# A change to a kernel

A Trainium2 kernel in Tile for eight cores. Each change is traced through the code before it is run; then its result is given, and at the end why.

## The inputs

From the reference program:

~~~python
kernel_name = 'mk_prb_d1_jaxref_r8_9b9305'
~~~

The reference program's inputs, by name, type and shape, before any split over the cores:

~~~text
L0_attn_X: bfloat16 [2, 1024, 256]
L0_attn_W_in: bfloat16 [768, 256]
L0_attn_b_in: bfloat16 [768]
L0_attn_W_out: bfloat16 [256, 256]
L0_attn_b_out: bfloat16 [256]
L0_ffn_gate_w: bfloat16 [64, 256]
L0_ffn_gate_up_proj: bfloat16 [64, 256, 192]
L0_ffn_down_proj: bfloat16 [64, 96, 256]
L0_ffn_shared_gate_w: bfloat16 [192, 256]
L0_ffn_shared_up_w: bfloat16 [192, 256]
L0_ffn_shared_down_w: bfloat16 [256, 192]
~~~

## The kernel

This version passes the check below.

~~~python
import numpy as np
import ml_dtypes
from concourse import mybir
import concourse.bass as bass
from concourse.ap import dram_disjoint_views
from concourse.masks import make_identity
from concourse.kernels.custom_comms.mesh import tile_mesh_allgather_device, tile_mesh_alltoall_device
G = [list(range(8))]
ALL = ("core_a", "core_b", "hbm")
F32 = mybir.dt.float32
BF = mybir.dt.bfloat16
F16 = mybir.dt.float16
U32 = mybir.dt.uint32
OP = mybir.AluOpType
AF = mybir.ActivationFunctionType
def input_shard_spec():
    return {
        "L0_attn_X": (None, ALL, None),
        "L0_ffn_gate_up_proj": (ALL, None, None),
        "L0_ffn_down_proj": (ALL, None, None),
    }
def _constants():
    bf = ml_dtypes.bfloat16
    p = np.arange(128)
    upper = np.concatenate([(p[:, None] <= p[None, :]).astype(np.float32), np.zeros((128, 1), np.float32)], 1)
    kk, e = p // 8, p % 8
    c = np.arange(64)
    cm = np.where(e[:, None, None] == np.arange(8)[None, :, None], c[None, None, :], -1).reshape(128, 512).astype(np.float32)
    kcol = (128.0 * kk - 4096.0)[:, None]
    slot = (128 - p % 64)[:, None]
    own = (np.arange(8)[None, None, :] == 2 * np.arange(4)[None, :, None] + (p // 64)[:, None, None]).reshape(128, 32)
    packed = np.concatenate([upper, cm, kcol, slot, own], 1).astype(bf)
    inv = 1.0 / 10000.0 ** (np.arange(0, 128, 2, dtype=np.float32) / np.float32(128))
    fr = np.arange(1024, dtype=np.float32)[:, None] * inv[None, :].astype(np.float32)
    fr = np.repeat(fr, 2, axis=1)
    sgn = np.where(np.arange(128) % 2 == 0, -1.0, 1.0)
    rope = np.stack([np.cos(fr), np.sin(fr) * sgn], 1).astype(bf)
    return packed, rope
def kernel(tc, ins, outs):
    nc = tc.nc
    packed_np, rope_np = _constants()
    packed_d = nc.inline_tensor(packed_np, name="k_packed")
    rope_d = nc.inline_tensor(rope_np, name="k_rope")
    xn_d = nc.dram_tensor("xn_all", [2048, 264], BF)
    with tc.manual_schedule(engines={mybir.EngineType.PE, mybir.EngineType.Activation, mybir.EngineType.DVE, mybir.EngineType.SP}), \
         tc.sbuf_pool(name="sb", bufs=1) as sb, tc.sbuf_pool(name="wk", bufs=2) as wk, \
         tc.psum_pool(name="pbase", bufs=1) as pbase, tc.psum_pool(name="pr", bufs=3) as pr, tc.psum_pool(name="pmm", bufs=2) as pmm:
        _body(tc, nc, ins, outs, packed_d, rope_d, xn_d, sb, wk, pbase, pr, pmm)
def _body(tc, nc, ins, outs, packed_d, rope_d, xn_d, sb, wk, pbase, pr, pmm):
    V, A, P, T, SP = nc.vector, nc.scalar, nc.gpsimd, nc.tensor, nc.sync
    def load(shape, src, name):
        t = sb.tile(shape, BF, name=name)
        SP.dma_start(out=t[:], in_=src)
        return t
    def rt(shape, dt, name):
        return pr.tile(shape, dt, name=name, tag="r")
    ident = sb.tile([128, 128], BF, name="ident")
    make_identity(nc, ident[:])
    x = load([128, 2, 256], ins["L0_attn_X"][:].rearrange("j p d -> p j d"), "x")
    gw = load([64, 256], ins["L0_ffn_gate_w"][:], "gw")
    win = load([128, 6, 256], ins["L0_attn_W_in"][:].rearrange("(m p) d -> p m d", p=128), "win")
    kp = load([128, 675], packed_d[:], "kp")
    sgw = [load([96, 2, 256], ins[f"L0_ffn_shared_{n}_w"][:].rearrange("(m p) d -> p m d", p=96), f"s{n}") for n in ("gate", "up")]
    b_in = ins["L0_attn_b_in"]
    wout = load([128, 2, 256], ins["L0_attn_W_out"][:].rearrange("(m p) d -> p m d", p=128), "wout")
    sdw = load([128, 2, 192], ins["L0_ffn_shared_down_w"][:].rearrange("(p m) d -> p m d", p=128), "sdw")
    bqk = load([128, 512], b_in[0:512].partition_broadcast(128), "bqk")
    bout = sb.tile([128, 256], BF, name="bout")
    bv = load([128, 2], b_in[512:768].rearrange("(c p) -> p c", p=128), "bv")
    pid = SP.partition_id()
    rope = sb.tile([128, 2, 128], BF, name="rope")
    gup = sb.tile([128, 8, 2, 192], BF, name="gup")
    dwn = sb.tile([96, 8, 256], BF, name="dwn")
    gup_in = ins["L0_ffn_gate_up_proj"][:].rearrange("e (p c) i -> p e (c i)", p=128)
    dwn_in = ins["L0_ffn_down_proj"][:].rearrange("e i h -> i e h")
    upper, cm, kcol, slot = kp[:, 0:129], kp[:, 129:641], kp[:, 641:642], kp[:, 642:643]
    own = kp[:, 643:675].rearrange("p (g e) -> p g e", g=4)
    half = sb.tile([128, 2], F32, name="half")
    P.memset(half[:], -0.5)
    mpad = sb.tile([128, 1 + 16, 8], BF, name="mpad")
    P.memset(mpad[:, 0:1, :], 0.0)
    wa = sb.tile([128, 2 + 16, 8], BF, name="wa")
    P.memset(wa[:, 0:2, :], 0.0)
    wb = sb.tile([128, 13 + 16, 8], BF, name="wb")
    P.memset(wb[:, 0:13, :], 0.0)
    iot = sb.tile([128, 2, 1024], F16, name="iot")
    pieces = [(0, 64), (64, 32), (96, 32)]
    def iota(j, after=None):
        for a, n in ((0, 64), (64, 32)):
            i = P.iota(iot[:, j, 8 * a:8 * a + 512].rearrange("p (s q t) -> p s q t", s=64 // n, q=8), [[n, 64 // n], [128, 8], [1, n]],
                   base=1024 * j + a, channel_multiplier=0, allow_small_or_imprecise_dtypes=True)
            if after is not None:
                behind(i, after)
    iota(0)
    fin = [sb.tile([128, 8, 256], BF, name=f"fin{j}") for j in range(2)]
    ones = sb.tile([128, 129], BF, name="ones")
    V.memset(ones[:], 1.0)
    warm = sb.tile([1, 1], F32, name="warm")
    V.memset(warm[:], 0.0)
    A.activation(warm[:], warm[:], AF.Exp)
    c128 = sb.tile([128, 1], F32, name="c128")
    V.memset(c128[:], 128.0)
    xg = sb.tile([128, 4, 264], BF, name="xg")
    V.memset(xg[:], 0.0)
    cs = sb.tile([128, 1], F32, name="cs")
    def late_load(out, in_, behind):
        l = SP.dma_start(out=out, in_=in_)
        tc.add_manual_dep(l.ins, behind.ins.name, mybir.DependencyInfo(mybir.DependencyClass.Sync, mybir.DependencyReason.DATA),
                          reason="expert weights behind the exchanges")
    def gup_load(a, b, behind):
        late_load(gup[:, a:b].rearrange("p e c i -> p e (c i)"), gup_in[:, a:b], behind)
    cw = sb.tile([128, 129], BF, name="cw")
    wps = pbase.tile([128, 128], F32, name="wps", tag="base")
    def keep_warm(n):
        for _ in range(n):
            T.matmul(wps[:], lhsT=ones[:, 0:128], rhs=ones[:, 0:128], start=True, stop=True)
    keep_warm(18)
    tx = rt([128, 2, 2, 128], BF, "tx")
    tg_ = rt([128, 2, 64], BF, "tgw")
    for j in range(2):
        for c in range(2):
            T.transpose(tx[:, j, c, :], x[:, j, c * 128:(c + 1) * 128], ident[:])
    for c in range(2):
        T.transpose(tg_[:, c, :], gw[:, c * 128:(c + 1) * 128], ident[0:64, 0:64])
    xT = sb.tile([128, 2, 2, 128], BF, name="xT")
    A.copy(xT[:], tx[:])
    st = sb.tile([128, 2, 6], F32, name="st")
    mv = sb.tile([128, 2, 2], F32, name="mv")
    V.bn_stats(st[:, 0, :], x[:, 0, :])
    V.bn_stats(st[:, 1, :], x[:, 1, :])
    gwT = sb.tile([128, 2, 64], BF, name="gwT")
    V.tensor_copy(gwT[:], tg_[:])
    V.bn_aggr(mv[:, 0, :], st[:, 0, :])
    V.bn_aggr(mv[:, 1, :], st[:, 1, :])
    ve = sb.tile([128, 2], F32, name="ve")
    V.tensor_scalar_add(ve[:], mv[:, :, 1], 1e-5)
    rstd = sb.tile([128, 2], F32, name="rstd")
    P.tensor_tensor(rstd[:], ve[:], half[:], op=OP.pow)
    nmean = sb.tile([128, 2], F32, name="nmean")
    V.tensor_scalar_mul(nmean[:], mv[:, :, 0], -1.0)
    csum_ps = pmm.tile([128, 64], F32, name="csum", tag="m")
    for c in range(2):
        T.matmul(csum_ps[:], lhsT=ones[:, 0:128], rhs=gwT[:, c, :], start=(c == 0), stop=(c == 1))
    nmr = sb.tile([128, 1], F32, name="nmr")
    P.tensor_tensor(nmr[:], nmean[:, 0:1], rstd[:, 0:1], op=OP.mult)
    csum = sb.tile([128, 64], F32, name="csum_sb")
    A.copy(csum[:], csum_ps[:])
    lg_ps = pmm.tile([128, 2, 64], F32, name="lg", tag="t")
    lg = sb.tile([128, 2, 64], F32, name="lg_sb")
    for j in range(2):
        for c in range(2):
            T.matmul(lg_ps[:, j, :], lhsT=xT[:, j, c, :], rhs=gwT[:, c, :], start=(c == 0), stop=(c == 1))
    for j in range(2):
        V.scalar_tensor_tensor(lg[:, j, :], csum[:], nmean[:, j:j + 1], lg_ps[:, j, :], op0=OP.mult, op1=OP.add)
    m8 = sb.tile([128, 2, 8], F32, name="m8")
    sndm = sb.tile([128, 8, 2, 8], BF, name="sndm")
    sndw = sb.tile([128, 2, 8, 8], BF, name="sndw")
    for j in range(2):
        V.max(m8[:, j, :], lg[:, j, :])
    V.tensor_tensor(sndm[:].rearrange("p s j e -> p j s e"), lg[:].rearrange("p j (s e) -> p j s e", s=8),
                    m8[:, :, 5:6].rearrange("p j (o u) -> p j o u", o=1).to_broadcast([128, 2, 8, 8]), op=OP.is_ge)
    tile_mesh_alltoall_device(tc, mpad[:, 1:17, :].rearrange("p (j r) e -> p j r e", j=2), sndm[:],
                              "R p S j e -> S p j R e", replica_groups=G, stream="m")
    mark = tc.keep_in_program_order(P.nop())
    xn = sb.tile([128, 2, 256], BF, name="xn")
    A.activation(xn[:, 0, :], x[:, 0, :], AF.Identity, bias=nmr[:, 0:1], scale=rstd[:, 0:1])
    nb = sb.tile([128, 2], F32, name="nb")
    zs = sb.tile([128, 2], F32, name="zs")
    rz = sb.tile([128, 2], F32, name="rz")
    ex = sb.tile([128, 2, 64], F32, name="ex")
    V.scalar_tensor_tensor(nb[:], m8[:, :, 0], -1.0, rstd[:], op0=OP.mult, op1=OP.mult)
    for j in range(2):
        A.activation(ex[:, j, :], lg[:, j, :], AF.Exp, bias=nb[:, j:j + 1], scale=rstd[:, j:j + 1], accum_out=zs[:, j:j + 1])
    V.tensor_scalar(xn[:, 1, :], x[:, 1, :], mv[:, 1, 0:1], rstd[:, 1:2], op0=OP.subtract, op1=OP.mult)
    V.tensor_copy(cs[:], slot)
    V.tensor_copy(cw[:, 128:129], kcol)
    keep_warm(5)
    winT = sb.tile([128, 2, 768], BF, name="winT")
    twin = []
    for c in range(2):
        twin.append(rt([128, 768], BF, "twin"))
        for m in range(6):
            T.transpose(twin[c][:, m * 128:(m + 1) * 128], win[:, m, c * 128:(c + 1) * 128], ident[:])
    A.copy(winT[:, 0, :], twin[0][:])
    txn = rt([128, 2, 2, 128], BF, "txn")
    for j in range(2):
        for c in range(2):
            T.transpose(txn[:, c, j, :], xn[:, j, c * 128:(c + 1) * 128], ident[:])
    V.tensor_add(wa[:, 2:18, :], mpad[:, 1:17, :], mpad[:, 0:16, :])
    V.tensor_add(wb[:, 13:29, :], wa[:, 2:18, :], wa[:, 0:16, :])
    V.reciprocal(rz[:], zs[:])
    xnT = sb.tile([128, 2, 2, 128], BF, name="xnT")
    V.tensor_copy(xnT[:], txn[:])
    def send_weights(j):
        return V.scalar_tensor_tensor(sndw[:, j], ex[:, j, :].rearrange("p (s e) -> p s e", s=8), rz[:, j:j + 1],
                                      sndm[:, :, j, :], op0=OP.mult, op1=OP.mult)
    send_weights(0)
    tw = pbase.tile([128, 2, 2, 256], BF, name="tw", tag="base")
    for c in range(2):
        for m in range(2):
            T.transpose(tw[:, 0, c, m * 128:(m + 1) * 128], wout[:, m, c * 128:(c + 1) * 128], ident[:])
    for ic in range(2):
        for m in range(2):
            T.transpose(tw[0:96, 1, ic, m * 128:(m + 1) * 128], sdw[:, m, ic * 96:(ic + 1) * 96], ident[:])
    cnt = pmm.tile([128, 129], F32, name="cnt", tag="m")
    T.matmul(cnt[:], lhsT=mpad[:, 1:17, :].rearrange("p k e -> p (k e)"), rhs=upper, start=True, stop=False)
    for s in (1, 5, 9, 13):
        T.matmul(cnt[:], lhsT=wb[:, 13 - s:29 - s, :].rearrange("p k e -> p (k e)"), rhs=ones[:], start=False, stop=(s == 13))
    tsg = rt([128, 2, 2, 192], BF, "tsg")
    for c in range(2):
        for w_ in range(2):
            for m in range(2):
                T.transpose(tsg[:, c, w_, m * 96:(m + 1) * 96], sgw[w_][:, m, c * 128:(c + 1) * 128], ident[0:96, 0:96])
    lohi = sb.tile([128, 2], F32, name="lohi")
    V.tensor_copy(lohi[:], cnt[:, 127:129])
    A.activation(cw[:, 0:128], cnt[:, 0:128], AF.Relu, bias=c128[:, 0:1], scale=-1.0)
    A.copy(winT[:, 1, :], twin[1][:])
    sgT = sb.tile([128, 2, 2, 192], BF, name="sgT")
    gea = sb.tile([128, 512], BF, name="gea")
    geb = sb.tile([128, 512], BF, name="geb")
    for h in range(2):
        if h == 1:
            wi = send_weights(1)
            gup_load(0, 2, wi)
            late_load(rope[:], rope_d[bass.ds(pid * 128, 128), :, :], wi)
            gup_load(2, 4, wi)
        sl = slice(h * 256, h * 256 + 256)
        V.tensor_scalar(gea[:, sl], cm[:, sl], lohi[:, 1:2], None, op0=OP.is_ge)
        V.tensor_scalar(geb[:, sl], cm[:, sl], lohi[:, 0:1], -1.0, op0=OP.is_ge, op1=OP.mult)
    parts = dram_disjoint_views(xn_d[:], 3)
    xs = sb.tile([128, 2, 256], F32, name="xs")
    table = [v.rearrange("(j r p) d -> p j r d", j=2, r=8) for v in parts]
    with tc.issue_after(mark.ins), tc.collective(replica_groups=G, shared_outs=parts, sems=3, stream="x") as cc:
        inc = [cc.remote_dma_broadcast_einops(table[j][:, j, :, 0:256], xn[:, j], remote_sem=cc.sems[j], repeat="R p d -> S p R d") for j in range(2)]
        tc.keep_in_program_order(P.tensor_tensor(xs[:], x[:], xn[:], op=OP.add))
        inc.append(cc.remote_dma_broadcast_einops(table[2][:, :, :, 256:264], sndw[:], remote_sem=cc.sems[2], rearrange="R p j S e -> S p j R e"))
        for k in range(3):
            cc.wait_inc(cc.sems[k], inc[k], acquire=[parts[k]])
    qk = sb.tile([128, 2, 2, 256], BF, name="qk_sb")
    ss = sb.tile([128, 2], F32, name="ss")
    def project(out, j, a, b, bias=None):
        for c in range(2):
            T.matmul(out, lhsT=xnT[:, c, j, :], rhs=winT[:, c, a:b], start=(c == 0), stop=(c == 1 and bias is None))
        if bias is not None:
            T.matmul(out, lhsT=ones[0:1, 0:128], rhs=bias, start=False, stop=True)
    def key_norm(j):
        sq = wk.tile([128, 256], F32, name="sq")
        A.activation(sq[:], qk[:, j, 1, :], AF.Square, accum_out=ss[:, j:j + 1])
    tcount = sb.tile([128, 4], F32, name="tcount")
    tokf = sb.tile([128, 4], F32, name="tokf")
    toki = sb.tile([128, 4], U32, name="toki")
    S = sb.tile([128, 4, 1024], BF, name="S")
    def gather(g):
        return P.indirect_dma_start(out=xg[:, g, :], out_offset=None, in_=xn_d[:],
                                    in_offset=bass.IndirectOffsetOnAxis(ap=toki[:, g:g + 1], axis=0), oob_is_err=False)
    ball = [pmm.tile([128, 2, 129], F32, name=f"ball{i}", tag="tm"[i]) for i in range(2)]
    qk_ps = [pmm.tile([128, 512], F32, name=f"qk{j}", tag="tm"[j]) for j in range(2)]
    for g in range(4):
        gs = slice(g * 128, (g + 1) * 128)
        T.matmul(ball[g // 2][:, g % 2, :], lhsT=gea[:, gs], rhs=cw[:], start=True, stop=False)
        T.matmul(ball[g // 2][:, g % 2, :], lhsT=geb[:, gs], rhs=cw[:], start=False, stop=True)
    A.copy(sgT[:], tsg[:])
    woT = sb.tile([128, 2, 256], BF, name="woT")
    A.copy(woT[:], tw[:, 0])
    sdT = sb.tile([96, 2, 128, 2], BF, name="sdT")
    A.copy(sdT[:].rearrange("p i d m -> p i m d"), tw[0:96, 1].rearrange("p i (m d) -> p i m d", m=2))
    project(qk_ps[0][:], 0, 0, 512)
    project(qk_ps[1][:], 1, 0, 512, bqk[0:1, :])
    for g in range(4):
        b_ = ball[g // 2][:, g % 2, :]
        junk = wk.tile([128, 128], BF, name="junk")
        V.tensor_scalar(junk[:], b_[:, 0:128], cs[:, 0:1], None, op0=OP.is_ge, op1=OP.add, accum_out=tcount[:, g:g + 1])
        ti = V.tensor_scalar(toki[:, g:g + 1], tcount[:, g:g + 1], b_[:, 128:129], 4096.0, op0=OP.add, op1=OP.add)
        gi = gather(g)
        if g % 2:
            i = g // 2
            V.scalar_tensor_tensor(tokf[:, g - 1:g + 1], tcount[:, g - 1:g + 1], 4096.0, ball[i][:, :, 128], op0=OP.add, op1=OP.add)
        if g == 1:
            qi = V.tensor_tensor(qk[:, 0].rearrange("p a d -> p (a d)"), qk_ps[0][:], bqk[:], op=OP.add)
            gup_load(4, 6, qi)
            key_norm(0)
            A.copy(qk[:, 1].rearrange("p a d -> p (a d)"), qk_ps[1][:])
            key_norm(1)
            A.activation(warm[:], warm[:], AF.Silu)
        if g == 3:
            late_load(dwn[:, 0:4], dwn_in[:, 0:4], ti)
    for st_ in ("a", "f", "c0", "c1", "c2", "g0", "g1", "g2"):
        tc.hold_ready_signals(replica_groups=G, stream=st_, behind=gi.ins)
    gs_ps = rt([96, 2, 256], F32, "gs")
    us_ps = rt([96, 2, 256], F32, "us")
    for w_, ps in ((0, gs_ps), (1, us_ps)):
        for m in range(2):
            for c in range(2):
                T.matmul(ps[:, m, :], lhsT=sgT[:, c, w_, m * 96:(m + 1) * 96],
                         rhs=xnT[:, c].rearrange("p j t -> p (j t)"), start=(c == 0), stop=(c == 1))
    v_ps = pbase.tile([128, 2, 256], F32, name="v", tag="base")
    for j in range(2):
        project(v_ps[:, j, :], j, 512, 768)
    ssil = sb.tile([96, 2, 256], BF, name="ssil")
    usb = sb.tile([96, 2, 256], BF, name="usb")
    def sel(g, j):
        return V.tensor_scalar(S[:, g, :], iot[:, j, :], tokf[:, g:g + 1], None, op0=OP.is_equal)
    t1 = sb.tile([128, 2, 2, 128], BF, name="t1")
    t2 = sb.tile([128, 2, 2, 64, 2], BF, name="t2")
    sn = rope[:, 1:2, :].rearrange("p a (i two) -> p a i two", two=2)
    def rotate(eng, a):
        rot = qk[:, :, a, 0:128]
        pair = rot.rearrange("p j (i two) -> p j i two", two=2)
        yield eng.tensor_tensor(t1[:, a], rot, rope[:, 0:1, :].to_broadcast([128, 2, 128]), op=OP.mult)
        for h in range(2):
            yield eng.tensor_tensor(t2[:, a, :, :, h], pair[:, :, :, 1 - h], sn[:, :, :, h].to_broadcast([128, 2, 64]), op=OP.mult)
        yield eng.tensor_tensor(rot, t1[:, a], t2[:, a].rearrange("p j i two -> p j (i two)"), op=OP.add)
    def behind(i, other):
        tc.add_manual_dep(i.ins, other.ins.name, mybir.DependencyInfo(mybir.DependencyClass.NoSync, mybir.DependencyReason.DATA),
                          reason="order on Pool")
    rk = sb.tile([128, 2], BF, name="rk")
    xgT = sb.tile([128, 4, 2, 128], BF, name="xgT")
    sil = sb.tile([96, 4, 128], BF, name="sil")
    hidT = sb.tile([96, 4, 128], BF, name="hidT")
    eo = sb.tile([128, 4, 256], BF, name="eo")
    wsl = sb.tile([128, 4], F32, name="wsl")
    gus = {}
    def fill(t, n):
        for _ in range(n):
            T.transpose(t, ident[:], ident[:])
    def ttile(name, n=0):
        t = pmm.tile([128, 2, 128], BF, name=name, tag="t")
        fill(t[:, 0], n)
        return t
    def ffn_x(g, t):
        for c in range(2):
            T.transpose(t[:, c, :], xg[:, g, c:256:2], ident[:])
        return t
    def ffn_xc(g, t):
        V.tensor_copy(xgT[:, g], t[:])
    def ffn_up(g):
        gus[g] = gu = rt([96, 2, 128], F32, "gu")
        for w_ in range(2):
            for h in range(2):
                for c in range(2):
                    T.matmul(gu[:, w_, h * 64:(h + 1) * 64], lhsT=gup[:, 2 * g + h, c, w_ * 96:(w_ + 1) * 96],
                             rhs=xgT[:, g, c, h * 64:(h + 1) * 64], start=(c == 0), stop=(c == 1))
        A.activation(sil[:, g, :], gu[:, 0], AF.Silu)
    def ffn_hid(g):
        V.tensor_tensor(hidT[:, g, :], sil[:, g, :], gus[g][:, 1], op=OP.mult)
    def ffn_w(g):
        wj = wk.tile([128, 8], F32, name="wj")
        V.scalar_tensor_tensor(wj[:], xg[:, g, 256:264], 1.0, own[:, g], op0=OP.mult, op1=OP.mult, accum_out=wsl[:, g:g + 1])
    def ffn_down(g):
        eps = rt([128, 256], F32, "eps")
        for h in range(2):
            T.matmul(eps[h * 64:(h + 1) * 64, :], lhsT=hidT[:, g, h * 64:(h + 1) * 64], rhs=dwn[:, 2 * g + h, :], start=True, stop=True)
        A.activation(eo[:, g, :], eps[:], AF.Copy, scale=wsl[:, g:g + 1])
    snd = [sb.tile([128, 8, 2, n], BF, name=f"csnd{k}") for k, (a, n) in enumerate(pieces)]
    rcv = [sb.tile([128, 8, 2, n], BF, name=f"crcv{k}") for k, (a, n) in enumerate(pieces)]
    cps = [[None, None] for _ in pieces]
    def bank(shape, name, tag):
        return rt(shape, F32, name) if tag == "r" else pmm.tile(shape, F32, name=name, tag=tag)
    def comb(g, k):
        a, n = pieces[k]
        for h in range(2):
            if g == 0:
                cps[k][h] = bank([128, 8 * n], f"cps{k}{h}", "mtr"[k])
            T.matmul(cps[k][h][:], lhsT=eo[:, g, h * 128:(h + 1) * 128], rhs=S[:, g, 8 * a:8 * (a + n)], start=(g == 0), stop=(g == 3))
    def exchange(k):
        evac = V.tensor_copy(snd[k][:, :, 0, :], cps[k][0][:].rearrange("p (q t) -> p q t", q=8))
        A.copy(snd[k][:, :, 1, :], cps[k][1][:].rearrange("p (q t) -> p q t", q=8))
        tile_mesh_alltoall_device(tc, rcv[k][:].rearrange("p r h t -> p r (h t)"), snd[k][:].rearrange("p q h t -> p q (h t)"),
                                  replica_groups=G, stream=f"c{k}")
        return evac
    def side(k, h):
        p = (64 * h, 32 * h, 64 + 32 * h)[k]
        return slice(p, p + pieces[k][1])
    def dense_pieces(j, ks):
        accs = [[bank([128, 128], f"acc{k}{h}", ("mm", "rt", "tr")[k][h]) for h in range(2)] for k in ks]
        for p in range(5):
            for k, acc in zip(ks, accs):
                a, n = pieces[k]
                if p == 0:
                    l, r = ident[:, a:a + n], xsb[:, j]
                elif p < 3:
                    l, r = hs[:, p - 1, j * 128 + a:j * 128 + a + n], sdT[:, p - 1].rearrange("p d m -> p (d m)")
                else:
                    l, r = qA[:, p - 3, j, a:a + n], woT[:, p - 3, :]
                for h in range(2):
                    i = T.matmul(acc[h][side(k, h), :], lhsT=l, rhs=r[:, h * 128:(h + 1) * 128], start=(p == 0), stop=False)
                    if p == 0 and h == 0:
                        acc.append(i)
        return accs
    def received(k, acc, out):
        a, n = pieces[k]
        for r in range(8):
            for h in range(2):
                T.matmul(acc[h][side(k, h), :], lhsT=rcv[k][:, r, h, :], rhs=ident[:], start=False, stop=(r == 7))
        moved = V.tensor_copy(out[a:a + n, 0:128], acc[0][side(k, 0), :])
        A.copy(out[a:a + n, 128:256], acc[1][side(k, 1), :])
        return moved
    kv = sb.tile([128, 2, 256], BF, name="kv")
    hs = sb.tile([96, 2, 256], BF, name="hs")
    qA = sb.tile([128, 2, 2, 128], BF, name="qA")
    apart = sb.tile([128, 8], F32, name="apart_sb")
    aall = sb.tile([128, 8, 8], F32, name="aall")
    asum = sb.tile([128, 8], F32, name="asum")
    late = sb.tile([128, 4], F32, name="late_tok")
    used = sb.tile([128, 4], F32, name="used_slot")
    xsb = sb.tile([128, 2, 256], BF, name="xsb")
    def attention_sums():
        apart_ps = pmm.tile([128, 2, 2, 2], F32, name="apart", tag="t")
        for j in range(2):
            for c in range(2):
                for w_, src in ((0, kv[:, j]), (1, qk[:, j, 1])):
                    T.matmul(apart_ps[:, w_, j, c:c + 1], lhsT=src[:, c * 128:(c + 1) * 128], rhs=rk[:, j:j + 1], start=True, stop=True)
        return apart_ps
    def attention_exchange(apart_ps):
        ksum = sb.tile([128, 2, 2], F32, name="ksum")
        V.tensor_tensor(ksum[:], apart_ps[:, 1], bv[:].rearrange("p (o c) -> p o c", o=1).to_broadcast([128, 2, 2]), op=OP.mult)
        V.tensor_tensor(apart[:, 0:4], apart_ps[:, 0].rearrange("p j c -> p (j c)"), ksum[:].rearrange("p j c -> p (j c)"), op=OP.add)
        tile_mesh_allgather_device(tc, aall[:], apart[:], "R p f -> S p R f", replica_groups=G, stream="a")
    def deliver(j, rows, o, stream):
        tile_mesh_allgather_device(tc, fin[j][rows], o[rows], "R p f -> S p R f", replica_groups=G, stream=stream)
    def store(j, rows, a=0, b=8):
        return SP.dma_start(out=outs[0][j].rearrange("(r p) d -> p r d", p=128)[rows, a:b], in_=fin[j][rows, a:b])
    def dense1(part):
        for c in range(2):
            if part == 0:
                T.matmul(base_ps[:, 0:256], lhsT=hs[:, c, 128:256], rhs=sdT[:, c].rearrange("p d m -> p (d m)"), start=(c == 0), stop=False)
            else:
                T.matmul(base_ps[:, 0:256], lhsT=qA[:, c, 1, :], rhs=woT[:, c, :], start=False, stop=(c == 1))
    def scaled_q(j):
        for c in range(2):
            A.activation(qA[:, c, j, :], tq[:, c, j, :], AF.Copy, scale=asum[:, 2 * j + c:2 * j + c + 1])
    turn = rotate(V, 1)
    for o, a, b, op in ((late, tokf, 1024.0, OP.is_ge), (used, tokf, 4096.0, OP.is_lt)):
        V.tensor_scalar(o[:], a[:], b, None, op0=op)
    V.tensor_tensor(apart[:, 4:8], used[:], late[:], op=OP.mult)
    next(turn)
    x0 = ffn_x(0, ttile("tx0"))
    x1 = ttile("tx1", 6)
    next(turn)
    V.tensor_scalar_max(ss[:], ss[:], 1e-24)
    gup_load(6, 8, next(turn))
    ffn_xc(0, x0)
    next(turn)
    A.activation(ssil[:], gs_ps[:], AF.Silu)
    ffn_up(0)
    first = sel(0, 0)
    late_load(dwn[:, 4:8], dwn_in[:, 4:8], first)
    late_load(bout[:], ins["L0_attn_b_out"][:].partition_broadcast(128), first)
    pw = P.tensor_tensor(rk[:], ss[:], half[:], op=OP.pow)
    behind(pw, gi)
    for i in rotate(P, 0):
        behind(i, pw)
    xb = P.tensor_tensor(xsb[:], xs[:], bout[:].rearrange("p (o d) -> p o d", o=1).to_broadcast([128, 2, 256]), op=OP.add)
    behind(xb, i)
    ffn_w(0)
    A.copy(usb[:], us_ps[:])
    ffn_x(1, x1)
    x2 = ttile("tx2", 6)
    ffn_xc(1, x1)
    ffn_up(1)
    ffn_hid(0)
    V.tensor_mul(kv[:, 1], qk[:, 1, 1, :], v_ps[:, 1])
    ffn_x(2, x2)
    V.tensor_mul(kv[:, 0], qk[:, 0, 1, :], v_ps[:, 0])
    ffn_down(0)
    ffn_xc(2, x2)
    ffn_hid(1)
    sums = attention_sums()
    attention_exchange(sums)
    iota(1, xb)
    ffn_up(2)
    ffn_w(1)
    x3 = ffn_x(3, ttile("tx3"))
    ffn_down(1)
    ffn_xc(3, x3)
    comb(0, 0)
    ffn_hid(2)
    for g in (2, 3):
        ffn_w(g)
    V.tensor_mul(hs[:], ssil[:], usb[:])
    ffn_up(3)
    sel(1, 0)
    tq = pmm.tile([128, 2, 2, 128], BF, name="tq", tag="t")
    for j in (1, 0):
        for c in range(2):
            T.transpose(tq[:, c, j, :], qk[:, j, 0, c * 128:(c + 1) * 128], ident[:])
    V.tensor_reduce(asum[:], aall[:].rearrange("p r f -> p f r"), axis=mybir.AxisListType.X, op=OP.add)
    ffn_hid(3)
    scaled_q(1)
    ffn_down(2)
    base_ps = pbase.tile([128, 260], F32, name="base_ps", tag="base")
    dense1(0)
    ffn_down(3)
    dense1(1)
    sel(3, 0)
    sel(2, 0)
    comb(1, 0)
    comb(2, 0)
    scaled_q(0)
    o1 = sb.tile([128, 256], BF, name="o1")
    V.tensor_tensor(o1[:], base_ps[:, 0:256], xsb[:, 1, :], op=OP.add)
    every = slice(0, 128)
    deliver(1, every, o1, "f")
    comb(3, 0)
    exchange(0)
    for g in range(4):
        comb(g, 1)
    fb = sb.tile([128, 4], BF, name="fb")
    V.tensor_copy(fb[:], asum[:, 4:8])
    flag4 = sb.tile([1, 4], F32, name="flag4")
    flagf = sb.tile([1, 1], F32, name="flagf")
    flag = sb.tile([1, 1], U32, name="flag")
    exchange(1)
    for g in range(4):
        comb(g, 2)
    evac = exchange(2)
    o0 = [sb.tile([128, 256], BF, name=f"o0{k}") for k in range(3)]
    rows = [slice(a, a + n) for a, n in pieces]
    def store1(a, b, other):
        tc.add_manual_dep(store(1, every, a, b).ins, other.ins.name, mybir.DependencyInfo(mybir.DependencyClass.Sync, mybir.DependencyReason.DATA),
                          reason="store behind the exchanges")
    store(1, every, 0, 2)
    store(1, every, 2, 4)
    accs = dense_pieces(0, [0])
    store1(4, 6, accs[0][2])
    for k in range(3):
        moved = received(k, accs[k], o0[k])
        deliver(0, rows[k], o0[k], f"g{k}")
        if k == 0:
            accs += dense_pieces(0, [1, 2])
            T.matmul(base_ps[0:1, 256:260], lhsT=ones[:, 0:1], rhs=fb[:], start=True, stop=True)
            A.activation(flag4[:], base_ps[0:1, 256:260], AF.Copy, accum_out=flagf[:])
            A.copy(flag[:], flagf[:])
        if k == 1:
            store1(6, 8, moved)
    for k in range(3):
        store(0, rows[k])
    fv = nc.values_load(flag[0:1, 0:1])
    with tc.If(fv > 0):
        for g in range(4):
            sel(g, 1)
        for k in range(3):
            for g in range(4):
                comb(g, k)
            exchange(k)
        accs = dense_pieces(1, [0])
        for k in range(3):
            full = sb.tile([128, 256], BF, name=f"full{k}")
            received(k, accs[k], full)
            deliver(1, rows[k], full, f"g{k}")
            if k == 0:
                accs += dense_pieces(1, [1, 2])
        for k in range(3):
            store(1, rows[k])
~~~

## The check

Each version is built for the chip and then run in the instruction-level simulator with its race detector on. The run must end, and the outputs must be finite and agree with the reference within bounds. A version can fail by a data race, a semaphore race, a deadlock, NaN or inf, wrong values, a read of memory that it has not written, or a refusal by the build. The simulator fills memory that was never written with NaN and refuses most reads of bytes that still belong to an earlier tile. Tile gives a tile its slot at its first write; tiles of one tag take their slots in the order in which the code first writes them, while other ready work may be reordered; a deadlock over slots is found when the kernel is built.

## Change 1, to the kernel above

~~~diff
--- before.py
+++ after.py
@@ -34,7 +34,8 @@
     fr = np.arange(1024, dtype=np.float32)[:, None] * inv[None, :].astype(np.float32)
     fr = np.repeat(fr, 2, axis=1)
     sgn = np.where(np.arange(128) % 2 == 0, -1.0, 1.0)
-    rope = np.stack([np.cos(fr), np.sin(fr) * sgn], 1).astype(bf)
+    rope = np.stack([np.cos(fr), np.sin(fr) * sgn], 1).reshape(8, 128, 2, 128)
+    rope = np.concatenate([rope, rope.transpose(0, 3, 2, 1)], 2).reshape(1024, 4, 128).astype(bf)
     return packed, rope
 def kernel(tc, ins, outs):
     nc = tc.nc
@@ -68,7 +69,7 @@
     bout = sb.tile([128, 256], BF, name="bout")
     bv = load([128, 2], b_in[512:768].rearrange("(c p) -> p c", p=128), "bv")
     pid = SP.partition_id()
-    rope = sb.tile([128, 2, 128], BF, name="rope")
+    rope = sb.tile([128, 4, 128], BF, name="rope")
     gup = sb.tile([128, 8, 2, 192], BF, name="gup")
     dwn = sb.tile([96, 8, 256], BF, name="dwn")
     gup_in = ins["L0_ffn_gate_up_proj"][:].rearrange("e (p c) i -> p e (c i)", p=128)
@@ -174,6 +175,9 @@
     V.tensor_scalar(xn[:, 1, :], x[:, 1, :], mv[:, 1, 0:1], rstd[:, 1:2], op0=OP.subtract, op1=OP.mult)
     V.tensor_copy(cs[:], slot)
     V.tensor_copy(cw[:, 128:129], kcol)
+    swap = sb.tile([128, 64, 2], BF, name="swap")
+    for h in range(2):
+        V.tensor_copy(swap[:, :, h], ident[:].rearrange("p (i two) -> p i two", two=2)[:, :, 1 - h])
     keep_warm(5)
     winT = sb.tile([128, 2, 768], BF, name="winT")
     twin = []
@@ -300,16 +304,16 @@
     usb = sb.tile([96, 2, 256], BF, name="usb")
     def sel(g, j):
         return V.tensor_scalar(S[:, g, :], iot[:, j, :], tokf[:, g:g + 1], None, op0=OP.is_equal)
-    t1 = sb.tile([128, 2, 2, 128], BF, name="t1")
-    t2 = sb.tile([128, 2, 2, 64, 2], BF, name="t2")
+    t1 = sb.tile([128, 2, 128], BF, name="t1")
+    t2 = sb.tile([128, 2, 64, 2], BF, name="t2")
     sn = rope[:, 1:2, :].rearrange("p a (i two) -> p a i two", two=2)
-    def rotate(eng, a):
-        rot = qk[:, :, a, 0:128]
+    def rotate():
+        rot = qk[:, :, 1, 0:128]
         pair = rot.rearrange("p j (i two) -> p j i two", two=2)
-        yield eng.tensor_tensor(t1[:, a], rot, rope[:, 0:1, :].to_broadcast([128, 2, 128]), op=OP.mult)
+        yield V.tensor_tensor(t1[:], rot, rope[:, 0:1, :].to_broadcast([128, 2, 128]), op=OP.mult)
         for h in range(2):
-            yield eng.tensor_tensor(t2[:, a, :, :, h], pair[:, :, :, 1 - h], sn[:, :, :, h].to_broadcast([128, 2, 64]), op=OP.mult)
-        yield eng.tensor_tensor(rot, t1[:, a], t2[:, a].rearrange("p j i two -> p j (i two)"), op=OP.add)
+            yield V.tensor_tensor(t2[:, :, :, h], pair[:, :, :, 1 - h], sn[:, :, :, h].to_broadcast([128, 2, 64]), op=OP.mult)
+        yield V.tensor_tensor(rot, t1[:], t2[:].rearrange("p j i two -> p j (i two)"), op=OP.add)
     def behind(i, other):
         tc.add_manual_dep(i.ins, other.ins.name, mybir.DependencyInfo(mybir.DependencyClass.NoSync, mybir.DependencyReason.DATA),
                           reason="order on Pool")
@@ -428,14 +432,18 @@
                 T.matmul(base_ps[:, 0:256], lhsT=qA[:, c, 1, :], rhs=woT[:, c, :], start=False, stop=(c == 1))
     def scaled_q(j):
         for c in range(2):
-            A.activation(qA[:, c, j, :], tq[:, c, j, :], AF.Copy, scale=asum[:, 2 * j + c:2 * j + c + 1])
-    turn = rotate(V, 1)
+            A.activation(qA[:, c, j, :], (qr[:, j, :], qT[:, 1, j, :])[c], AF.Copy, scale=asum[:, 2 * j + c:2 * j + c + 1])
+    turn = rotate()
     for o, a, b, op in ((late, tokf, 1024.0, OP.is_ge), (used, tokf, 4096.0, OP.is_lt)):
         V.tensor_scalar(o[:], a[:], b, None, op0=op)
     V.tensor_tensor(apart[:, 4:8], used[:], late[:], op=OP.mult)
     next(turn)
     x0 = ffn_x(0, ttile("tx0"))
-    x1 = ttile("tx1", 6)
+    tq = pmm.tile([128, 2, 2, 128], BF, name="tq", tag="m")
+    for c in range(2):
+        for j in range(2):
+            T.transpose(tq[:, c, j, :], qk[:, j, 0, c * 128:(c + 1) * 128], ident[:])
+    x1 = ttile("tx1", 2)
     next(turn)
     V.tensor_scalar_max(ss[:], ss[:], 1e-24)
     gup_load(6, 8, next(turn))
@@ -448,10 +456,12 @@
     late_load(bout[:], ins["L0_attn_b_out"][:].partition_broadcast(128), first)
     pw = P.tensor_tensor(rk[:], ss[:], half[:], op=OP.pow)
     behind(pw, gi)
-    for i in rotate(P, 0):
-        behind(i, pw)
-    xb = P.tensor_tensor(xsb[:], xs[:], bout[:].rearrange("p (o d) -> p o d", o=1).to_broadcast([128, 2, 256]), op=OP.add)
-    behind(xb, i)
+    qT = sb.tile([128, 2, 2, 128], BF, name="qT")
+    qr = sb.tile([128, 2, 128], BF, name="qr")
+    qs = sb.tile([128, 2, 128], BF, name="qs")
+    A.copy(qT[:, 0], tq[:, 0])
+    i = P.tensor_tensor(qr[:], qT[:, 0], rope[:, 2:3, :].to_broadcast([128, 2, 128]), op=OP.mult)
+    behind(i, pw)
     ffn_w(0)
     A.copy(usb[:], us_ps[:])
     ffn_x(1, x1)
@@ -463,6 +473,14 @@
     ffn_x(2, x2)
     V.tensor_mul(kv[:, 0], qk[:, 0, 1, :], v_ps[:, 0])
     ffn_down(0)
+    A.copy(qT[:, 1], tq[:, 1])
+    tswap = pmm.tile([128, 2, 128], F32, name="tswap", tag="m")
+    T.matmul(tswap[:], lhsT=swap[:].rearrange("p i two -> p (i two)"), rhs=qT[:, 0], start=True, stop=True)
+    i = P.tensor_tensor(qs[:], tswap[:], rope[:, 3:4, :].to_broadcast([128, 2, 128]), op=OP.mult)
+    behind(i, pw)
+    i = P.tensor_tensor(qr[:], qr[:], qs[:], op=OP.add)
+    xb = P.tensor_tensor(xsb[:], xs[:], bout[:].rearrange("p (o d) -> p o d", o=1).to_broadcast([128, 2, 256]), op=OP.add)
+    behind(xb, i)
     ffn_xc(2, x2)
     ffn_hid(1)
     sums = attention_sums()
@@ -480,20 +498,16 @@
     V.tensor_mul(hs[:], ssil[:], usb[:])
     ffn_up(3)
     sel(1, 0)
-    tq = pmm.tile([128, 2, 2, 128], BF, name="tq", tag="t")
-    for j in (1, 0):
-        for c in range(2):
-            T.transpose(tq[:, c, j, :], qk[:, j, 0, c * 128:(c + 1) * 128], ident[:])
     V.tensor_reduce(asum[:], aall[:].rearrange("p r f -> p f r"), axis=mybir.AxisListType.X, op=OP.add)
+    base_ps = pbase.tile([128, 260], F32, name="base_ps", tag="base")
     ffn_hid(3)
     scaled_q(1)
+    dense1(0)
     ffn_down(2)
-    base_ps = pbase.tile([128, 260], F32, name="base_ps", tag="base")
-    dense1(0)
     ffn_down(3)
     dense1(1)
+    sel(2, 0)
     sel(3, 0)
-    sel(2, 0)
     comb(1, 0)
     comb(2, 0)
     scaled_q(0)
~~~

### Trace

1. Hunks in order.
   - `_constants`: `rope` becomes [1024, 4, 128]; planes 2 and 3 are per-core transposed tables.
   - The SBUF tile `rope` grows to [128, 4, 128].
   - New tile `swap` [128, 64, 2] BF: two V copies from `ident`.
   - `t1`, `t2` halve; `rotate()` handles only plane 1 (keys) on V.
   - `scaled_q` reads `qr` for c=0 and `qT[:, 1]` for c=1.
   - `tq` moves to tag "m", written right after `tx0`; fills for `tx1` drop from 6 to 2.
   - The Pool rotation and early `xb` go; `qT`, `qr`, `qs` arrive, with an A copy and a Pool multiply.
   - After `ffn_down(0)`: second A copy, a `tswap` PSUM tile with a matmul, Pool multiply, Pool add, `xb`.
   - The old `tq` on tag "t" goes; `base_ps` and `dense1(0)` move before `ffn_down(2)`; `sel(2, 0)` and `sel(3, 0)` swap.

2. The rope table. `np.stack` gives [1024, 2, 128]; the reshape gives [8 cores, 128 tokens, 2, 128 dims]. `rope.transpose(0, 3, 2, 1)` gives [8, 128 dims, 2, 128 tokens]. Concatenated on axis 2 it is [8, 128, 4, 128], then [1024, 4, 128]. Is the load still of matching shape? `rope_d[bass.ds(pid * 128, 128), :, :]` is [128, 4, 128], equal to the tile. For core 3 it starts at row 384, the core's own block. Planes 0 and 1 keep token rows for the key path; 2 and 3 have dims on partitions, as `qT` has. Values and extents agree.

3. `swap`. Who writes it before the matmul? For h=0, `swap[:, i, 0] = ident[:, 2i+1]`; for h=1, `swap[:, i, 1] = ident[:, 2i]`. All 128 columns are written by V. A matmul computes lhsT.T @ rhs, so output row 0 is `qT` row 1, row 1 is row 0, row 127 is row 126. That is the partner, multiplied by plane 3, whose sign is -1 for even dims. The formula matches the old `pair[:, :, :, 1 - h]`.

4. Key rotation. `rot = qk[:, :, 1, 0:128]` is [128, 2, 128], `t1` has that shape, and `t2[:, :, :, h]` is [128, 2, 64]. The generator yields four instructions, and `next(turn)` occurs four times, one of them inside `gup_load(6, 8, next(turn))`. Every byte of `t2` is written by h=0 and h=1 before the final add. This place is sound.

5. `tq` and tag "m", two slots. First writes on "m" run: `csum`, `cnt`, `ball1`, `qk1`, then `tq`, `tswap`, then `cps00`, `cps01`. `tq` needs the slot of `ball1` or that of `qk1`; the readers of `ball1` (the g=2, 3 V instructions and `tokf`) stand earlier in the code. `tswap` needs the other slot; `qk1` is read by `A.copy(qk[:, 1]...)`, also earlier. `cps00` and `cps01` need both slots, so `tq` must be released: its readers are `A.copy(qT[:, 0], tq[:, 0])` and `A.copy(qT[:, 1], tq[:, 1])`, both before `comb(0, 0)`. They also need `tswap` released by the Pool multiply, which awaits only the matmul, the rope load and `pw`. Does that close a cycle? `pw` needs `ss` and follows `gi`; neither depends on `cps00` or `cps01`. No slot cycle appears. Sizes: `tq` is 2*2*128*2 = 1024 bytes and `tswap` is 2*128*4 = 1024 bytes, each within a 2 KiB bank.

6. `tq` contents. It transposes `qk[:, j, 0, ...]` for c, j in 0, 1. Plane 0 is written by the V add for j=0 and the A copy for j=1, both before. The removed Pool rotation no longer modifies these bytes, so the unrotated q is transposed, and `qr` applies rotation to c=0 only. Dims 128 to 255 stay unrotated, as before, so no stale or doubly rotated read follows.

7. Operand legality of the new instructions. `A.copy(qT[:, 0], tq[:, 0])`: ScalarE reads bf16 PSUM and writes SBUF, legal. The `tswap` matmul: bf16 operands in SBUF, fp32 output of 256 columns, legal. `P.tensor_tensor(qr[:], qT[:, 0], rope[:, 2:3, :]...)`: all SBUF, legal for GpSimd. The next is `P.tensor_tensor(qs[:], tswap[:], rope[:, 3:4, :].to_broadcast([128, 2, 128]), op=OP.mult)`. Where does `tswap` live? `tswap = pmm.tile([128, 2, 128], F32, name="tswap", tag="m")`, and `pmm` is opened by `tc.psum_pool(name="pmm", bufs=2)`. The engine is `P`, bound by `V, A, P, T, SP = nc.vector, nc.scalar, nc.gpsimd, nc.tensor, nc.sync`. So GpSimd takes a PSUM operand.

8. Is there any copy between? No line moves `tswap` to SBUF; the multiply names `tswap[:]` directly, and `P` is a concrete engine, not `nc.any`, so no routing can move it. The Trainium skill's page on PSUM states that GpSimd has no PSUM read or write port and that a GpSimd instruction with a PSUM operand fails the verifier. None of the existing Pool instructions (`rstd`, `nmr`, `xs`, `rk`, `xb` and the others) has a PSUM operand, so this is the first such read. The refusal does not depend on schedule or data.

9. Remaining places. `base_ps` takes the single "base" slot from `v`, whose readers are the two `kv` multiplies, earlier on V. `dense1(0)` opens the group and `dense1(1)` continues it; the matmuls between them write `eps` in other banks. `scaled_q(1)` reads `qr` after the Pool add and `qT[:, 1]` after the A copy; `asum` is reduced first. `sel(2, 0)` and `sel(3, 0)` write separate planes of `S`, both before `comb(2, 0)` and `comb(3, 0)`. `behind(xb, i)` and `iota(1, xb)` point backwards in program order. `fill` in `ttile("tx1", 2)` still precedes the real transposes. None of these fails.

10. Weighing. Table, swap matrix, slots and accumulation order hold up. One fault stands: the Pool multiply reading `tswap` in PSUM. It is certain on every schedule and is met while the kernel is built, before any value or race could be observed. The forecast is a refusal by the build.

Verdict before the run: the build refuses it (chance of passing: 2 in 100).

### Result

The version was refused by the build.

~~~text
ValueError: I-530 (InstTensorTensor): ins[0], tensor 'tswap_528', is in PSUM, which the Pool engine (nc.gpsimd) cannot read or write, and the compiler refuses it. Issue this instruction on nc.vector or nc.scalar, or give it a tensor in SBUF
~~~

## Trying a fix

Steps 7 and 8 of the trace found this fault. I-530 is the `P.tensor_tensor` into `qs`, and `ins[0]`, `tswap_528`, is its `tswap[:]` operand. The multiply belongs on `V`, without the Pool-only edge `behind(i, pw)`; the later add keeps its Pool order through `qr`.

~~~diff
--- before.py
+++ after.py
@@ -477,6 +477,5 @@
     tswap = pmm.tile([128, 2, 128], F32, name="tswap", tag="m")
     T.matmul(tswap[:], lhsT=swap[:].rearrange("p i two -> p (i two)"), rhs=qT[:, 0], start=True, stop=True)
-    i = P.tensor_tensor(qs[:], tswap[:], rope[:, 3:4, :].to_broadcast([128, 2, 128]), op=OP.mult)
-    behind(i, pw)
+    V.tensor_tensor(qs[:], tswap[:], rope[:, 3:4, :].to_broadcast([128, 2, 128]), op=OP.mult)
     i = P.tensor_tensor(qr[:], qr[:], qs[:], op=OP.add)
     xb = P.tensor_tensor(xsb[:], xs[:], bout[:].rearrange("p (o d) -> p o d", o=1).to_broadcast([128, 2, 256]), op=OP.add)
~~~

`V` may read one PSUM input, and `rope` and `qs` are in SBUF; every other Pool operand is in SBUF too. On `V` the multiply now stands in fixed program order and waits for the `tswap` matmul, whose inputs come from earlier lines, so no cycle closes. `cps00` or `cps01` waits for this earlier read. The remaining risk is a second fault in the moved `tq` or `base_ps`, hidden by the refusal; the traced slots make that unlikely. Chance of passing: 87 in 100.

The patched version passed the check.

The run confirms that the build accepts the multiply on `V` and that the outputs agree; the patched version was not run on a chip. The patch cures the fault and gives up Pool's part in that multiply, so later `V` work waits behind it. A ScalarE copy of `tswap` into SBUF would keep it on Pool. "every other Pool operand is in SBUF too" is false: `gather` reads `xn_d`, which is in DRAM.

## Why change 1 failed

The deciding rule is that GpSimd has no access to PSUM, whatever the data or the schedule; it stands in the builder's message and in the Trainium skill's page on PSUM. In the kernel before the change Pool rotated `qk` in SBUF, and `tq` was read by ScalarE, so no Pool instruction met a PSUM tile.

On a chip. The build refuses this version, so no program exists and nothing reaches a chip.

The trace in hindsight. Step 7 decided it: it looked up the memory of `tswap` and the engine behind `P`, and step 8 confirmed that no line copies the tile out first. The first build stopped there, so the table, slot and order arguments of steps 2 to 6 and 9 were not tested by it. The patched version leaves the lines they concern unchanged, except that the multiply which releases `tswap` in step 5 is now on `V`. It passes as a whole, which supports them without testing any one alone. No second fault showed.

To carry over. When a change gives a Pool instruction a new operand, input or output, trace that tile to the pool it was allocated from, because GpSimd can neither read nor write PSUM and the build refuses the instruction.
